# A change to a kernel

A Trainium2 kernel in Tile. Each change is traced through the code before it is run; then its result is given, and at the end why.

## The inputs

The reference program's inputs, by name, type and shape:

~~~text
L0_attn_hidden_states: float32 [4, 256, 512]
L0_attn_Wq: float32 [512, 512]
L0_attn_Wk: float32 [128, 512]
L0_attn_Wv: float32 [128, 512]
L0_attn_Wo: float32 [512, 512]
L0_ffn_w_gate: float32 [8, 170, 64]
L0_ffn_w_up: float32 [8, 170, 64]
L0_ffn_w_down: float32 [8, 64, 170]
L1_attn_Wq: float32 [512, 512]
L1_attn_Wk: float32 [512, 512]
L1_attn_Wv: float32 [512, 512]
L1_attn_Wo: float32 [512, 512]
L1_ffn_qweight: int32 [64, 512]
L1_ffn_qzeros: int32 [4, 64]
L1_ffn_scales: float16 [4, 512]
L1_ffn_g_idx: int32 [512]
L1_ffn_bias: float16 [512]
L2_attn_Wq: float32 [512, 512]
L2_attn_Wk: float32 [512, 128]
L2_attn_Wv: float32 [512, 128]
L2_attn_Wo: float32 [512, 512]
L2_ffn_w1: float32 [1792, 512]
L2_ffn_w1_scale: float32 [14, 4]
L2_ffn_w3: float32 [1792, 512]
L2_ffn_w3_scale: float32 [14, 4]
L2_ffn_w2: float32 [512, 1792]
L2_ffn_w2_scale: float32 [4, 14]
L3_attn_Wq: float32 [512, 512]
L3_attn_Wk: float32 [512, 128]
L3_attn_Wv: float32 [512, 128]
L3_attn_Wo: float32 [512, 512]
L3_ffn_U1: float32 [512, 128]
L3_ffn_V1: float32 [128, 2752]
L3_ffn_U2: float32 [1376, 128]
L3_ffn_V2: float32 [128, 512]
L3_ffn_b1: float32 [2752]
L3_ffn_b2: float32 [512]
~~~

## The kernel

This version passes the check below. Parts that the changes do not touch are left out, as marked.

~~~python
import math
from contextlib import ExitStack
import numpy as np
import concourse.bass as bass
import concourse.tile as tile
from concourse import mybir
from concourse.masks import make_identity
F32 = mybir.dt.float32
F32R = mybir.dt.float32r
BF16 = mybir.dt.bfloat16
F16 = mybir.dt.float16
I32 = mybir.dt.int32
# ... lines 13 to 17 left out
P = 128
D = 512
NB = 4
S = 256
NH = 32
# ... lines 23 to 26 left out
KROWS = 105
# ... lines 28 to 84 left out
def prep(inp):
    f = {k: np.asarray(v) for k, v in inp.items()}
    wall, where = [], {}
    def add(name, arr):
        where[name] = (sum(a.shape[0] for a in wall), arr.shape[0])
        wall.append(np.ascontiguousarray(arr, dtype=arr.dtype))
# ... lines 91 to 129 left out
    wd = f["L0_ffn_w_down"]
# ... lines 131 to 133 left out
        for i, d0, n in segs:
# ... lines 135 to 165 left out
    sd = np.zeros((P, 11, 8), np.float32)
    for t, segs in enumerate(L0_TILES):
        row = 0
        for i, d0, n in segs:
# ... lines 170 to 172 left out
    rowc = np.zeros((9, 2, S), np.float32)
    for j, cut in enumerate(CUTS):
        rowc[j, 0] = (np.arange(S) < cut)
        rowc[j, 1] = np.where(np.arange(S) >= cut, -BIG, 0.0)
# ... lines 177 to 181 left out
    a["shz"] = np.tile((np.arange(8) * 4).astype(np.int32), (4, 64))
    a["gid"] = np.arange(4, dtype=np.float32).reshape(4, 1)
# ... lines 184 to 186 left out
    return a, where
class Builder:
    def __init__(self, ctx, tc, A, where, out, nlayers=4):
        self.tc, self.nc, self.A, self.where, self.out = tc, tc.nc, A, where, out
        self.ctx = ctx
# ... lines 192 to 198 stand in the diff
        self.ps = pool("ps", space=PSUM)
        self.dr = pool("dr", space=DRAM)
    def uid(self, s):
        self.n += 1
        return f"{s}_{self.n}"
    def t(self, tag, shape, dtype, bufs):
        return self.sb.tile(shape, dtype, tag=tag, name=self.uid(tag), bufs=bufs)
    def p(self, tag, bufs, shape=(P, 512), dtype=F32):
# ... lines 207 to 226 stand in the diff
        nc.vector.tensor_copy(self.identb, self.ident)
# ... lines 228 to 285 stand in the diff
        nc.gpsimd.tensor_tensor(dst[:, 1, :], src, dst[:, 0, :], ALU.subtract)
    def wtile(self):
        return self.t("w", [P, 2, 512], F32R, self.NW)
    def piece(self, name, j, scale=None):
# ... lines 290 to 296 stand in the diff
                st.rearrange("p (a b) -> p a b", a=4),
                st.rearrange("p (a b) -> p a b", a=4),
                scale.unsqueeze(2).broadcast_to([P, 4, 128]),
                ALU.mult,
            )
        w = self.wtile()
        self.split(w, st)
        return w
    def mac(self, out, lw, rw, first, last):
# ... lines 306 to 313 left out
    def norm(self, b, xs):
        nc = self.nc
        mv = self.t("mv", [P, 2, 2], F32, 2)
        for i in range(2):
            st6 = self.t("st6", [P, 6], F32, 2)
            nc.vector.bn_stats(st6, xs[i])
            nc.vector.bn_aggr(mv[:, i, :], st6)
        v = self.t("nv", [P, 2], F32, 2)
        y = self.t("ny", [P, 2], F32, 2)
        z = self.t("nz", [P, 2], F32, 2)
        nc.vector.tensor_scalar(v, mv[:, :, 1], EPS, None, ALU.add)
        yi = y.bitcast(I32)
        nc.vector.tensor_scalar(yi, v.bitcast(I32), 1, None, ALU.logical_shift_right)
        nc.vector.tensor_scalar(yi, yi, -1.0, float(0x5F3759DF), ALU.mult, ALU.add)
        for _ in range(3):
            nc.vector.tensor_tensor(z, y, y, ALU.mult)
            nc.vector.scalar_tensor_tensor(z, z, -0.5, v, ALU.mult, ALU.mult)
            nc.vector.scalar_tensor_tensor(y, z, 1.5, y, ALU.add, ALU.mult)
        xT = self.xT[b // 2]
        for i in range(2):
            xn = self.fwork()
            nc.vector.tensor_scalar(xn, xs[i], mv[:, i, 0:1], y[:, i : i + 1], ALU.subtract, ALU.mult)
            pt = self.mm()
            for kt in range(4):
                nc.tensor.transpose(pt[:, kt * P : (kt + 1) * P], xn[:, kt * P : (kt + 1) * P], self.ident)
            sl = slice((b % 2) * S + i * P, (b % 2) * S + (i + 1) * P)
            pt3 = pt.rearrange("p (k t) -> p k t", k=4)
            nc.scalar.copy(xT[:, 0, :, sl], pt3)
            nc.vector.tensor_tensor(xT[:, 1, :, sl], pt3, xT[:, 0, :, sl], ALU.subtract)
    def xt(self, pair, kt, sl=slice(0, 512)):
        return (self.xT[pair][:, 0, kt, sl], self.xT[pair][:, 1, kt, sl])
    @staticmethod
    def wk(w, kt):
# ... lines 347 to 353 stand in the diff
        else:
            ti = 2 if layer == 2 else 0
            cos = self.rope[:, ti, :]
            sin = self.rope[:, ti + 1, :]
            ps3 = ps.rearrange("p (b s) -> p b s", b=2)
            q3 = q.rearrange("p (b s) -> p b s", b=2)
            t2 = self.fwork()
            t23 = t2.rearrange("p (b s) -> p b s", b=2)
            nc.vector.tensor_tensor(q3, ps3, cos[:, None, :].broadcast_to([P, 2, S]), ALU.mult)
            nc.vector.tensor_tensor(t23[0:64], ps3[64:128], sin[64:128, None, :].broadcast_to([64, 2, S]), ALU.mult)
            nc.vector.tensor_tensor(t23[64:128], ps3[0:64], sin[0:64, None, :].broadcast_to([64, 2, S]), ALU.mult)
            nc.vector.tensor_tensor(q, q, t2, ALU.add)
        nc.scalar.copy(pr[:, 0, :], q)
        nc.gpsimd.tensor_tensor(q, q, pr[:, 0, :], ALU.subtract)
        nc.vector.tensor_copy(pr[:, 1, :], q)
        nc.vector.tensor_tensor(pr[:, 2, :], q, pr[:, 1, :], ALU.subtract)
        for b in range(2):
            nc.sync.dma_start(dst[b], pr[:, :, b * S : (b + 1) * S])
    def project(self, layer, pair, W):
        nc = self.nc
        nk = 4 if layer == 1 else 1
        qd = self.dr.tile([3, P, 2, 4, S], BF16, tag="qd", name=self.uid("qd"), bufs=2)
        kd = self.dr.tile([2, nk, 3, P, S], BF16, tag=f"kd{nk}", name=self.uid("kd"), bufs=2)
        for kind, n in (("k", nk), ("q", 4)):
            for r in range(n):
                ps = self.mm()
                for kt in range(4):
                    self.mac(ps, self.wk(W[kind][r], kt), self.xt(pair, kt), kt == 0, kt == 3)
                if kind == "q":
                    dst = [qd[:, :, b, r, :].rearrange("c p s -> p c s") for b in range(2)]
                else:
                    dst = [kd[b, r].rearrange("c p s -> p c s") for b in range(2)]
                self.parts(layer, ps, dst)
        if layer != 1:
            ps = self.mm()
            for kt in range(4):
                self.mac(ps, self.wk(W["v"][0], kt), self.xt(pair, kt), kt == 0, kt == 3)
            vt = self.fwork()
            nc.scalar.copy(vt, ps)
            for b in (2 * pair, 2 * pair + 1):
# ... lines 394 to 400 stand in the diff
            if layer != 1:
                nc.tensor.transpose(pv[:, 0:P], vt[:, bb * S + kt * P : bb * S + (kt + 1) * P], self.ident)
                pv5 = pv[:, 0:P].rearrange("p (h c d) -> p h c d", h=2, d=16)
                for h in range(2):
                    nc.scalar.copy(V[0][:, kt, h, :, 16 * h : 16 * h + 16], pv5[:, h])
            else:
                tok = slice(bb * S + kt * P, bb * S + (kt + 1) * P)
                for k4 in range(4):
                    w = W["v"][k4]
                    self.mac(pv, self.xt(b // 2, k4, tok), (w[:, 0, :], w[:, 1, :]), k4 == 0, k4 == 3)
                pv5 = pv.rearrange("p (t h c d) -> p t h c d", t=4, h=2, d=16)
                for t in range(4):
                    for h in range(2):
                        nc.scalar.copy(V[t][:, kt, h, :, 16 * h : 16 * h + 16], pv5[:, t, h])
    class Unit:
        pass
    def unit_load(self, layer, b, rh, qd, kd):
        nc = self.nc
        u = self.Unit()
# ... lines 420 to 428 stand in the diff
                        u.K[r][p0 : p0 + 16 * n].rearrange("p g s -> p (g s)"),
                        src[None].broadcast_to([n, 16, 8 * S]),
                    )
        for p0, n in ((0, 3), (48, 2), (80, 1)):
            nc.sync.dma_start(
                u.Q[p0 : p0 + 16 * n],
                qd[0:n, :, bb, 2 * rh : 2 * rh + 2].rearrange("c (d g) r s -> (c d) g r s", g=8),
            )
        return u
    def unit_max(self, u):
        nc = self.nc
        Q, K, causal = u.Q, u.K, u.causal
        m = self.t("m", [P, 2, 16], F32, 2)
        kr0 = KROWS - 3
        for qt in range(2):
            nkey = P if (causal and qt == 0) else S
            nh = 512 // nkey
            for h0 in range(0, 16, nh):
                ps = self.sc()
                for j in range(nh):
                    g, r = divmod(h0 + j, 2)
# ... lines 450 to 456 stand in the diff
                    )
                ps3 = ps.rearrange("p (h k) -> p h k", k=nkey)
                if causal:
                    for i in range(4):
                        k0 = nkey - P + i * 32
# ... lines 462 to 479 left out
        for qt in range(2):
# ... lines 481 to 484 left out
    def unit_values(self, u):
        nc = self.nc
        Q, K, V, causal = u.Q, u.K, u.V, u.causal
# ... lines 488 to 504 left out
        for half in range(2):
# ... lines 506 to 538 left out
            else:
                for tt in range(2):
                    pts = []
                    for c in range(4):
# ... lines 543 to 553 left out
                        yield
                    for kt in range(2):
                        for c in range(4):
                            avmm(
                                c,
                                av[half][:, tt * S : (tt + 1) * S],
                                V[2 * u.rh + tt][:, kt, half, c, :],
                                pts[c][:, kt * S : (kt + 1) * S],
                                kt == 0,
                                kt == 1,
                            )
        num = self.work()
        nc.scalar.copy(num, av[0])
        rc = self.t("rc", [P, 16, 2], F32, 2)
        for half in range(2):
            sums = self.work()
            nc.vector.transpose(sums, av[half])
            d4 = sums.rearrange("p (b h s) -> p b h s", b=16, h=2)
            nc.vector.reciprocal(rc[:, :, half : half + 1], d4[:, :, 1 - half, 0:1])
        nc.vector.copy_predicated(num, self.hmask.broadcast_to([P, 512]), av[1])
        rx = self.work()
        nc.vector.tensor_copy(
            rx.rearrange("p (b h s) -> p b h s", b=16, h=2), rc.unsqueeze(3).broadcast_to([P, 16, 2, 16])
        )
        rt = self.work()
        nc.vector.transpose(rt, rx)
        nc.vector.tensor_tensor(num, num, rt, ALU.mult)
# ... lines 581 to 619 stand in the diff
            w = W["o"][r]
            self.mac(ps, (lhs(r, 0), lhs(r, 1)), (w[:, 0, :], w[:, 1, :]), r == 0, r == 3)
        s_out(qt, ps)
    def gated(self, pg, pu, tscale, bg=None, bu=None):
        nc = self.nc
        th = self.fwork()
        h = self.fwork()
        if bg is None:
            nc.scalar.activation(th, pg, AF.Tanh, scale=tscale)
            nc.vector.scalar_tensor_tensor(h, th, 1.0, pg, ALU.add, ALU.mult)
            nc.vector.tensor_tensor(h, h, pu, ALU.mult)
        else:
            nc.scalar.activation(th, pg, AF.Tanh, scale=tscale, bias=bg[1])
            z = self.fwork()
            nc.scalar.activation(z, pg, AF.Identity, bias=bg[0])
            nc.vector.scalar_tensor_tensor(h, th, 1.0, z, ALU.add, ALU.mult)
            nc.vector.scalar_tensor_tensor(h, pu, bu, h, ALU.add, ALU.mult)
        hs = self.t("hs", [P, 2, 512], F32R, self.NH)
        self.split(hs, h)
        return hs
    def silu_inplace(self, i):
        nc = self.nc
# ... lines 642 to 648 stand in the diff
            for tt in range(4):
                i = pair * 4 + tt
                ps = self.mm()
                n = len(wd)
                for j in range(n):
                    h = hs[pair][j]
                    sl = slice(tt * P, (tt + 1) * P)
                    self.mac(ps, (h[:, 0, sl], h[:, 1, sl]), wd[j], j == 0, j == n - 1)
                if chunk_first:
                    nc.scalar.activation(self.f[i], ps, AF.Copy if isinstance(cf, float) else AF.Identity, scale=cf)
                else:
# ... lines 660 to 665 stand in the diff
        for i in range(q):
            b = a + (n - a) // (q - i)
            out.append(range(a, b))
            a = b
        return out
    def ffn0(self):
        nc, A = self.nc, self.A
        ones = self.c.tile([P, P], F32, tag="ones", name="ones")
        nc.vector.memset(ones, 1.0)
        base = {}
        thr = self.c.tile([P, 3, 3], F32, tag="thr", name="thr")
        acc = self.t("acc3", [P, 6], F32, 1)
        nc.vector.memset(acc, 0.0)
        raw = {}
        for n, name in enumerate(("wg0", "wu0", "wd0s")):
            halves = []
            rows = 64 if n < 2 else P
            for i in range(2 if n < 2 else 1):
                r = self.wtile().bitcast(F32).rearrange("p a b -> p (a b)")[:, :680]
                nc.sync.dma_start(r, A[name][:, i * 680 : i * 680 + 680])
                nc.vector.tensor_reduce(
                    acc[:rows, 2 * n + i : 2 * n + i + 1], r[:rows], AX.X, ALU.add, apply_absolute_value=True
                )
                halves.append(r)
            pt = self.mm()
            nc.vector.tensor_tensor(acc[:, 2 * n : 2 * n + 1], acc[:, 2 * n : 2 * n + 1], acc[:, 2 * n + 1 : 2 * n + 2], ALU.add)
            nc.tensor.matmul(pt[:, 0:1], ones, acc[:, 2 * n : 2 * n + 1], start=True, stop=True)
            nc.vector.tensor_scalar(thr[:, n, 0:1], pt[:, 0:1], 1.0 / 87040.0, None, ALU.mult)
            nc.vector.tensor_scalar(thr[:, n, 1:2], thr[:, n, 0:1], 0.5, None, ALU.mult)
            nc.vector.tensor_scalar(thr[:, n, 2:3], thr[:, n, 0:1], -0.5, None, ALU.mult)
            if n < 2:
                for r in halves:
                    for c0 in (0, 340):
                        a = self.fwork()[:, :340]
                        rr = r[:, c0 : c0 + 340]
                        nc.vector.tensor_scalar(a, rr, thr[:, n, 2:3], None, ALU.is_lt)
                        nc.vector.scalar_tensor_tensor(rr, rr, thr[:, n, 1:2], a, ALU.is_gt, ALU.subtract)
                base[n] = [r.rearrange("p (j o) -> p j o", o=170) for r in halves]
        cf = self.c.tile([P, 1], F32, tag="cf0", name="cf0")
        nc.vector.tensor_tensor(cf, thr[:, 0, 0:1], thr[:, 1, 0:1], ALU.mult)
        nc.vector.scalar_tensor_tensor(cf, cf, 0.25, thr[:, 2, 0:1], ALU.mult, ALU.mult)
        chunks = self.chunks(11, self.CH)
        for ci, ch in enumerate(chunks):
            wd, hs = [], [[], []]
            for t in ch:
                w = self.wtile()
                for n in range(2):
                    wv = w[:, n, :].rearrange("p (k m) -> p k m", k=4)
                    row = 0
                    for k, d0, cnt in L0_TILES[t]:
                        for kt in range(4):
                            jj = (2 * kt) ^ k
                            nc.scalar.activation(
                                wv[:, kt, row : row + cnt],
                                base[n][jj // 4][:, jj % 4, d0 : d0 + cnt],
                                AF.Identity,
                                scale=self.sgn[:, kt * 8 + k : kt * 8 + k + 1],
# ... lines 723 to 729 stand in the diff
                    st3, st3, self.sgn[:, 32 + t * 8 : 40 + t * 8].unsqueeze(2).broadcast_to([P, 8, 64]), ALU.mult
                )
                a = self.fwork()
                nc.vector.tensor_scalar(a, st, thr[:, 2, 2:3], None, ALU.is_lt)
                if len(wd) % 2 == 0:
                    wd2 = self.wtile()
                d = wd2[:, len(wd) % 2, :]
                nc.vector.scalar_tensor_tensor(d, st, thr[:, 2, 1:2], a, ALU.is_gt, ALU.subtract)
                wd.append((d[:nrow],))
                for pair in range(2):
                    pg, pu = self.mm(), self.mm()
                    for kt in range(4):
                        self.mac(pg[:nrow], (w[:, 0, kt * P : kt * P + nrow],), self.xt(pair, kt), kt == 0, kt == 3)
                    for kt in range(4):
                        self.mac(pu[:nrow], (w[:, 1, kt * P : kt * P + nrow],), self.xt(pair, kt), kt == 0, kt == 3)
                    th = self.fwork()
                    h = self.fwork()
                    nc.scalar.activation(th[:nrow], pg[:nrow], AF.Tanh, scale=thr[:nrow, 0, 1:2])
                    nc.vector.scalar_tensor_tensor(h[:nrow], th[:nrow], 1.0, pg[:nrow], ALU.add, ALU.mult)
                    nc.vector.tensor_tensor(h[:nrow], h[:nrow], pu[:nrow], ALU.mult)
# ... lines 750 to 761 stand in the diff
        zii = zi.bitcast(I32)[:4]
        nc.vector.tensor_tensor(
            zii.rearrange("p (a b) -> p a b", b=8),
            qz.unsqueeze(2).broadcast_to([4, 64, 8]),
            shzi[:4].rearrange("p (a b) -> p a b", b=8),
# ... lines 767 to 773 stand in the diff
        nc.vector.tensor_copy(zs[:, 1, :], s16)
        gi = self.fwork().bitcast(I32)[:4]
        nc.sync.dma_start(gi, A["gi"].broadcast_to([4, 512]))
        gf = self.fwork()[:4]
        gn = self.fwork()[:4]
        nc.vector.tensor_copy(gf, gi)
        nc.vector.tensor_scalar(gn, gf, 0.0, 4.0, ALU.is_lt, ALU.mult)
        nc.vector.tensor_tensor(gf, gf, gn, ALU.add)
# ... lines 782 to 799 stand in the diff
            )
            nc.vector.tensor_tensor(qii, qii, shq.broadcast_to([P, 512]), ALU.logical_shift_right)
            nc.vector.tensor_scalar(qii, qii, 15, None, ALU.bitwise_and)
            pz, psc = self.mm(), self.mm()
            nc.tensor.matmul(pz, oh[:, kt * P : (kt + 1) * P], zs[:, 0, :], start=True, stop=True)
            nc.tensor.matmul(psc, oh[:, kt * P : (kt + 1) * P], zs[:, 1, :], start=True, stop=True)
            qf = self.fwork()
            nc.vector.tensor_copy(qf, qii)
            nc.vector.tensor_tensor(qf, qf, pz, ALU.subtract)
            w16 = self.fwork().bitcast(F16)[:, :512]
            nc.vector.tensor_tensor(w16, qf, psc, ALU.mult)
            if kt % 2 == 0:
                w2 = self.wtile()
            w = w2[:, kt % 2, :]
            nc.vector.tensor_copy(w, w16)
            ws.append(w)
        for i in range(8):
# ... lines 817 to 825 stand in the diff
        nc.sync.dma_start(
            sc.rearrange("p a b c -> p (a b c)"),
            A["s2"].rearrange("a b c -> (a b c)")[None, :].broadcast_to([P, 168]),
        )
        chunks = self.chunks(14, self.CH)
        for ci, ch in enumerate(chunks):
            hs, wd = [[], []], []
            for ft in ch:
                w1 = self.piece("w13", 2 * ft, sc[:, 0, ft, :])
                w3 = self.piece("w13", 2 * ft + 1, sc[:, 1, ft, :])
                for pair in range(2):
                    pg, pu = self.mm(), self.mm()
                    for kt in range(4):
                        self.mac(pg, self.wk(w1, kt), self.xt(pair, kt), kt == 0, kt == 3)
# ... lines 840 to 857 stand in the diff
            ps = self.mm()
            for kt in range(4):
                self.mac(ps, self.wk(u1, kt), self.xt(pair, kt), kt == 0, kt == 3)
            t = self.t("hs", [P, 2, 512], F32R, self.NH)
# ... lines 862 to 868 stand in the diff
        for ci, ch in enumerate(chunks):
            hs = [[], []]
            for ft in ch:
                if ft % 2 == 0:
                    v1 = self.piece("fv1", ft // 2)
                o = (ft % 2) * 2
                for pair in range(2):
                    pg, pu = self.mm(), self.mm()
                    self.mac(pg, self.wk(v1, o), pr[pair], True, True)
                    self.mac(pu, self.wk(v1, o + 1), pr[pair], True, True)
# ... lines 879 to 884 stand in the diff
                ps = self.mm()
                for j, ft in enumerate(ch):
                    h = hs[pair][j]
                    self.mac(ps, self.wk(u2, ft % 4), (h[:, 0, :], h[:, 1, :]), j == 0, j == len(ch) - 1)
                if ci == 0:
                    nc.scalar.copy(zt[pair], ps)
                else:
                    nc.vector.tensor_tensor(zt[pair], ps, zt[pair], ALU.add)
        v2 = self.piece("fv2", 0)
        for pair in range(2):
            z = self.t("at", [P, 2, 512], F32R, 2)
            self.split(z, zt[pair])
            for tt in range(4):
                i = pair * 4 + tt
# ... lines 899 to 959 stand in the diff
    arrays, where = prep(inputs)
    nc = _bacc.Bacc("TRN2", target_bir_lowering=False, num_devices=1)
    A, feed = {}, {}
    for k, v in arrays.items():
        v = np.ascontiguousarray(v)
        feed[f"in_{k}_dram"] = v
        A[k] = nc.dram_tensor(f"in_{k}_dram", v.shape, mybir.dt.from_np(v.dtype), kind="ExternalInput").ap()
    out = nc.dram_tensor("out_0_dram", (1024, 512), F32, kind="ExternalOutput").ap()
    with tile.TileContext(nc) as tc, ExitStack() as ctx:
        Builder(ctx, tc, A, where, out).run()
    r = _run(nc, [feed], core_ids=[0])
    return r.results[0]["out_0_dram"].reshape(4, 256, 512)
~~~

## The check

Each version is built for the chip and then run in the instruction-level simulator with its race detector on. The run must end, and the outputs must be finite and agree with the reference within bounds. A version can fail by a data race, a semaphore race, a deadlock, NaN or inf, wrong values, a read of memory that it has not written, or a refusal by the build. The simulator fills memory that was never written with NaN and refuses most reads of bytes that still belong to an earlier tile. Tile gives a tile its slot at its first write; tiles of one tag take their slots in the order in which the code first writes them, while other ready work may be reordered; a deadlock over slots is found when the kernel is built.

## Change 1, to the kernel above

~~~diff
--- before.py
+++ after.py
@@ -192,7 +192,9 @@
         self.nl = nlayers
         self.n = 0
         self.nu = 0
-        self.NW, self.NP, self.NWK, self.NH, self.CH, self.NFK, self.NX, self.NAT = 10, 6, 4, 5, 2, 4, 2, 2
+        self.NW, self.NP, self.NWK, self.NH, self.CH, self.NFK, self.NX, self.NAT = 10, 6, 4, 5, 2, 4, 3, 2
+        self.NST, self.NPR = 2, 2
+        self.PORTION = [[14] * 5, [8] * 5, [15] * 5, [6] * 5]
         pool = lambda name, bufs=1, **k: ctx.enter_context(tc.tile_pool(name=name, bufs=bufs, **k))
         self.c = pool("const")
         self.sb = pool("sb")
@@ -207,20 +209,16 @@
         return self.ps.tile(list(shape), dtype, tag=tag, name=self.uid(tag), bufs=bufs)
     def work(self):
         return self.t("wk", [P, 512], F32, self.NWK)
-    def xtile(self):
-        return self.t("xw", [P, 2, D], F32, self.NX)
     def fwork(self):
         return self.t("fk", [P, 512], F32, self.NFK)
     def sc(self):
         return self.p("sc", 3)
     def mm(self):
         return self.p("mm", 3)
+    def ct(self, name, shape, dtype=F32):
+        return self.c.tile(shape, dtype, tag=name, name=name)
     def consts(self):
-        nc, c, A = self.nc, self.c, self.A
-        def ct(name, shape, dtype=F32):
-            return c.tile(shape, dtype, tag=name, name=name)
-        self.xd = [A["x"]] + [self.dr.tile([1024, D], F32, tag=f"xd{i}", name=f"xd{i}", bufs=1) for i in range(3)]
-        self.sd = [self.dr.tile([1024, D], F32, tag=f"sd{i}", name=f"sd{i}", bufs=1) for i in range(4)]
+        nc, A, ct = self.nc, self.A, self.ct
         self.ident = ct("ident", [P, P])
         make_identity(nc, self.ident)
         self.identb = ct("identb", [P, P], BF16)
@@ -228,58 +226,38 @@
         self.rope = ct("rope", [P, 4, S])
         nc.sync.dma_start(self.rope, A["rope"])
         self.m32 = ct("m32", [32, 128], BF16)
-        st = self.t("st", [P, 512], F32, 2)
+        st = self.t("st", [P, 512], F32, self.NST)
         nc.sync.dma_start(st[:32, :128], A["m32"])
         nc.vector.tensor_copy(self.m32, st[:32, :128])
         self.hmask = ct("hmask", [P, 1], I32)
         nc.sync.dma_start(self.hmask, A["hmask"])
-        rowc = self.t("st", [P, 512], F32, 2)
+        rowc = self.t("st", [P, 512], F32, self.NST)
         nc.sync.dma_start(rowc[:KROWS, :], A["rowc"])
-        self.NQ = 2
-        self.Q = [ct(f"Q{i}", [P, 8, 2, S], BF16) for i in range(self.NQ)]
-        self.Kc = [ct(f"K{i}", [P, 8, S], BF16) for i in range(2)]
-        self.Vc = [ct(f"V{i}", [P, 2, 2, 4, 32], F32) for i in range(4)]
-        for i in range(self.NQ):
+        self.kc = [self.dr.tile([9, 8 * S], BF16, tag=f"kc{i}", name=f"kc{i}", bufs=1) for i in range(2)]
+        for i in range(2):
+            r = self.t("pr", [P, 8, S], BF16, self.NPR)
+            if i == 1:
+                nc.vector.memset(rowc[96:102, S:], 0.0)
+            nc.vector.tensor_copy(r[96:105], rowc[96:105, None, S:].broadcast_to([9, 8, S]))
+            nc.sync.dma_start(self.kc[i], r[96:105].rearrange("p g s -> p (g s)"))
+        self.Q = [ct(f"Q{i}", [P, 8, 2, S], BF16) for i in range(2)]
+        for q in self.Q:
             nc.vector.tensor_copy(
-                self.Q[i][96:105].rearrange("p g r s -> p (g r) s"),
-                rowc[96:105, None, 0:S].broadcast_to([9, 16, S]),
+                q[96:105].rearrange("p g r s -> p (g r) s"), rowc[96:105, None, 0:S].broadcast_to([9, 16, S])
             )
-        for v in self.Vc:
+        self.Vs = [ct(f"V{i}", [P, 2, 2, 4, 32], F32) for i in range(8)]
+        for v in self.Vs:
             nc.gpsimd.memset(v, 1.0)
-        self.krows(self.Kc, True, rowc)
         self.sgn = ct("sgn", [P, 120])
         nc.sync.dma_start(self.sgn, A["sgn"])
-        self.epsz = ct("epsz", [P, 1])
-        nc.vector.memset(self.epsz, 0.0)
-    def krows(self, tiles, causal, rowc=None):
-        nc = self.nc
-        if rowc is None:
-            rowc = self.t("st", [P, 512], F32, 2)
-            nc.sync.dma_start(rowc[:KROWS, :], self.A["rowc"])
-        if not causal:
-            nc.vector.memset(rowc[96:102, S:], 0.0)
-        for k in tiles:
-            nc.vector.tensor_copy(k[96:105], rowc[96:105, None, S:].broadcast_to([9, 8, S]))
-    def kv(self, layer):
-        nc = self.nc
-        if layer != 1:
-            if layer == 2:
-                self.krows(self.Kc, True)
-            self.K = lambda b, rh: [self.Kc[b % 2]] * 2
-            self.V = lambda b: [self.Vc[b]] * 4
-            return
-        ex = [self.t("hs", [P, 2, 512], F32R, self.NH) for _ in range(4)]
-        k2 = [e.bitcast(BF16).rearrange("p a (g s) -> p (a g) s", s=S) for e in ex[:2]]
-        v2 = []
-        for e in ex[2:]:
-            e = e.bitcast(F32)
-            nc.gpsimd.memset(e, 1.0)
-            v2 += [e[:, a, :].rearrange("p (k h c d) -> p k h c d", k=2, h=2, c=4) for a in range(2)]
-        self.krows(self.Kc + k2, False)
-        ks = [self.Kc, k2]
-        vs = [self.Vc, v2]
-        self.K = lambda b, rh: ks[rh]
-        self.V = lambda b: vs[b % 2]
+    def ktile(self, causal):
+        k = self.t("K", [P, 8, S], BF16, 4)
+        self.nc.sync.dma_start(k[96:105].rearrange("p g s -> p (g s)"), self.kc[0 if causal else 1])
+        return k
+    def V(self, layer, b):
+        if layer == 1:
+            return self.Vs[4 * (b % 2) : 4 * (b % 2) + 4]
+        return [self.Vs[(b + 4) % 8 if layer == 2 else b]] * 4
     def split(self, dst, src):
         nc = self.nc
         nc.scalar.copy(dst[:, 0, :], src)
@@ -290,7 +268,7 @@
         nc = self.nc
         i0, n = self.where[name]
         assert j < n
-        st = self.t("st", [P, 512], F32, 2)
+        st = self.t("st", [P, 512], F32, self.NST)
         nc.sync.dma_start(st, self.A["wall"][i0 + j])
         if scale is not None:
             nc.vector.tensor_tensor(
@@ -347,7 +325,7 @@
         return (w[:, 0, kt * P : (kt + 1) * P], w[:, 1, kt * P : (kt + 1) * P])
     def parts(self, layer, ps, dst):
         nc = self.nc
-        pr = self.t("pr", [P, 3, 512], BF16, 2)
+        pr = self.t("pr", [P, 8, S], BF16, self.NPR)[:, 0:6, :].rearrange("p (c b) s -> p c (b s)", c=3)
         q = self.fwork()
         if layer == 1:
             nc.scalar.copy(q, ps)
@@ -394,7 +372,7 @@
                 self.values(layer, b, W, vt)
         return qd, kd
     def values(self, layer, b, W, vt):
-        nc, V = self.nc, self.V(b)
+        nc, V = self.nc, self.V(layer, b)
         bb = b % 2
         for kt in range(2):
             pv = self.sc()
@@ -420,9 +398,14 @@
         u.layer, u.b, u.rh, u.causal = layer, b, rh, layer != 1
         bb = b % 2
         self.nu += 1
-        u.Q, u.K, u.V = self.Q[self.nu % self.NQ], self.K(b, rh), self.V(b)
-        if rh == 0 or not u.causal:
-            for r in range(1 if u.causal else 2):
+        u.Q, u.V = self.Q[self.nu % 2], self.V(layer, b)
+        if rh == 1 and u.causal:
+            u.K = self.lastK
+        else:
+            n = 1 if u.causal else 2
+            u.K = [self.ktile(u.causal) for _ in range(n)] * (3 - n)
+            self.lastK = u.K
+            for r in range(n):
                 for p0, part, n in ((0, 0, 3), (48, 1, 2), (80, 2, 1)):
                     src = kd[bb, 0 if u.causal else 2 * rh + r, part].rearrange("(d g) s -> d (g s)", g=8)
                     nc.sync.dma_start(
@@ -450,7 +433,7 @@
                     nc.tensor.matmul(
                         ps[:, j * nkey : (j + 1) * nkey],
                         Q[0:kr0, g, r, qt * P : (qt + 1) * P],
-                        K[r][0:kr0, g, 0:nkey],
+                        K[r % len(K)][0:kr0, g, 0:nkey],
                         start=True,
                         stop=not causal,
                         skip_group_check=True,
@@ -581,39 +564,6 @@
         u.at = self.t("at", [P, 2, 512], F32R, self.NAT)
         self.split(u.at, num)
         yield
-    def attention(self, layer, units, W, s_out, between):
-        def both(ga, gb):
-            a = b = True
-            while a or b:
-                if b:
-                    b = next(gb, 0) is None
-                if a:
-                    a = next(ga, 0) is None
-        live = {}
-        def load(n):
-            if n < len(units):
-                b, rh = units[n]
-                if n in between:
-                    between[n]()
-                live[n] = self.unit_load(layer, b, rh, *self.scratch[b // 2])
-        load(0)
-        load(1)
-        for _ in self.unit_max(live[0]):
-            pass
-        for n in range(len(units)):
-            b, rh = units[n]
-            nxt = self.unit_max(live[n + 1]) if n + 1 < len(units) else iter(())
-            both(nxt, self.unit_values(live[n]))
-            load(n + 2)
-            if rh == 1:
-                att = [live[n - 1].at, live[n].at]
-                for qt in range(2):
-                    self.oproj(
-                        W,
-                        qt,
-                        lambda r, hl: att[r // 2][:, hl, (r % 2) * S + qt * P : (r % 2) * S + (qt + 1) * P],
-                        lambda q, ps: s_out(b, q, ps),
-                    )
     def oproj(self, W, qt, lhs, s_out):
         ps = self.sc()
         for r in range(4):
@@ -642,7 +592,6 @@
         th = self.fwork()
         nc.scalar.activation(th, self.f[i], AF.Tanh)
         nc.vector.scalar_tensor_tensor(self.f[i], th, 1.0, self.f[i], ALU.add, ALU.mult)
-        self.combine(i)
     def down(self, hs, wd, chunk_first, chunk_last, cf):
         nc = self.nc
         for pair in range(2):
@@ -660,6 +609,7 @@
                     nc.vector.scalar_tensor_tensor(self.f[i], ps, cf, self.f[i], ALU.mult, ALU.add)
                 if chunk_last:
                     self.silu_inplace(i)
+                yield
     def chunks(self, n, k):
         q = -(-n // k)
         out, a = [], 0
@@ -723,7 +673,7 @@
                             )
                         row += cnt
                     nrow = row
-                st = self.t("st", [P, 512], F32, 2)
+                st = self.t("st", [P, 512], F32, self.NST)
                 nc.sync.dma_start(st, A["wd0"][t])
                 st3 = st.rearrange("p (k o) -> p k o", k=8)
                 nc.vector.tensor_tensor(
@@ -750,12 +700,13 @@
                     h2 = self.t("hs", [P, 2, 512], F32R, self.NH)
                     self.split(h2[:nrow], h[:nrow])
                     hs[pair].append(h2[:nrow])
-            self.down(hs, wd, ci == 0, ci == len(chunks) - 1, cf)
+                    yield
+            yield from self.down(hs, wd, ci == 0, ci == len(chunks) - 1, cf)
     def ffn1(self):
         nc, A = self.nc, self.A
         qz = self.fwork().bitcast(I32)[:4, :64]
         nc.sync.dma_start(qz, A["qz"])
-        shz = self.t("st", [P, 512], F32, 2)
+        shz = self.t("st", [P, 512], F32, self.NST)
         shzi = shz.bitcast(I32)
         nc.sync.dma_start(shzi[:4], A["shz"])
         zi = self.fwork()
@@ -767,7 +718,7 @@
             ALU.logical_shift_right,
         )
         nc.vector.tensor_scalar(zii, zii, 15, None, ALU.bitwise_and)
-        zs = self.wtile()[:4]
+        zs = self.t("hs", [P, 2, 512], F32R, self.NH)[:4]
         nc.vector.tensor_scalar(zs[:, 0, :], zii, 1.0, None, ALU.add)
         s16 = self.fwork().bitcast(F16)[:4, :512]
         nc.sync.dma_start(s16, A["sc1"])
@@ -782,18 +733,18 @@
         nc.vector.tensor_scalar(gf, gf, 0.0, 3.0, ALU.max, ALU.min)
         gid = self.t("gid", [4, 1], F32, 1)
         nc.sync.dma_start(gid, A["gid"])
-        ohb = self.wtile()
+        ohb = self.t("hs", [P, 2, 512], F32R, self.NH)
         oh = ohb[:4, 0, :]
         nc.vector.tensor_scalar(oh, gf, gid, None, ALU.is_equal)
         shq = self.t("shq", [P, 1], I32, 1)
         nc.sync.dma_start(shq, A["shq"])
-        bias = self.wtile().bitcast(F32)[:, 1, :]
+        bias = self.fwork()
         b16 = self.fwork().bitcast(F16)[:, :512]
         nc.sync.dma_start(b16, A["bias1"].broadcast_to([P, 512]))
-        nc.vector.tensor_copy(bias, b16)
+        nc.vector.tensor_scalar(bias, b16, 0.5, None, ALU.mult)
         ws = []
         for kt in range(4):
-            qi = self.t("st", [P, 512], F32, 2)
+            qi = self.t("st", [P, 512], F32, self.NST)
             qii = qi.bitcast(I32)
             nc.sync.dma_start(
                 qii, A["qw"][kt * 16 : kt * 16 + 16, None, :].broadcast_to([16, 8, 512])
@@ -817,9 +768,9 @@
             ps = self.mm()
             for kt in range(4):
                 self.mac(ps, self.xt(i // 4, kt, slice((i % 4) * P, (i % 4 + 1) * P)), (ws[kt],), kt == 0, kt == 3)
-            nc.vector.tensor_tensor(self.f[i], ps, bias, ALU.add)
-            nc.gpsimd.tensor_scalar(self.f[i], self.f[i], 0.5, None, ALU.mult)
+            nc.vector.scalar_tensor_tensor(self.f[i], ps, 0.5, bias, ALU.mult, ALU.add)
             self.silu_inplace(i)
+            yield
     def ffn2(self):
         nc, A = self.nc, self.A
         sc = self.c.tile([P, 3, 14, 4], F32, tag="s2", name="s2")
@@ -840,18 +791,20 @@
                     for kt in range(4):
                         self.mac(pu, self.wk(w3, kt), self.xt(pair, kt), kt == 0, kt == 3)
                     hs[pair].append(self.gated(pg, pu, 0.5))
+                    yield
             for ft in ch:
                 w2 = self.piece("w2", ft, sc[:, 2, ft, :])
                 wd.append((w2[:, 0, :], w2[:, 1, :]))
-            self.down(hs, wd, ci == 0, ci == len(chunks) - 1, 0.25)
+            yield from self.down(hs, wd, ci == 0, ci == len(chunks) - 1, 0.25)
     def ffn3(self):
         nc, A = self.nc, self.A
         b1 = self.c.tile([P, 2, 12], F32, tag="b1", name="b1")
         nc.sync.dma_start(b1.rearrange("p a b -> p (a b)"), A["b1"])
         b1h = self.c.tile([P, 12], F32, tag="b1h", name="b1h")
         nc.vector.tensor_scalar(b1h, b1[:, 0, :], 0.5, None, ALU.mult)
-        b2 = self.wtile().bitcast(F32)[:, 0, :]
+        b2 = self.fwork()
         nc.sync.dma_start(b2, A["b2"].broadcast_to([P, 512]))
+        nc.gpsimd.tensor_scalar(b2, b2, 0.5, None, ALU.mult)
         u1 = self.piece("fu1", 0)
         pr = []
         for pair in range(2):
@@ -862,7 +815,7 @@
             nc.scalar.copy(t[:, 0, :], ps)
             nc.vector.tensor_tensor(t[:, 1, :], ps, t[:, 0, :], ALU.subtract)
             pr.append((t[:, 0, :], t[:, 1, :]))
-        ztt = self.wtile().bitcast(F32)
+        ztt = self.t("hs", [P, 2, 512], F32R, self.NH).bitcast(F32)
         zt = [ztt[:, i, :] for i in range(2)]
         chunks = self.chunks(11, self.CH)
         chunks = [range(0, 2), range(2, 4), range(4, 6), range(6, 8), range(8, 10), range(10, 11)]
@@ -879,6 +832,7 @@
                     hs[pair].append(
                         self.gated(pg, pu, 0.5, (b1[:, 0, ft : ft + 1], b1h[:, ft : ft + 1]), b1[:, 1, ft : ft + 1])
                     )
+                    yield
             if ci % 2 == 0:
                 u2 = self.piece("fu2", ci // 2)
             for pair in range(2):
@@ -899,61 +853,115 @@
                 ps = self.mm()
                 sl = slice(tt * P, (tt + 1) * P)
                 self.mac(ps, (z[:, 0, sl], z[:, 1, sl]), (v2[:, 0, :], v2[:, 1, :]), True, True)
-                nc.vector.scalar_tensor_tensor(self.f[i], ps, 0.5, b2, ALU.mult, ALU.add)
-                nc.gpsimd.tensor_scalar(self.f[i], self.f[i], 0.5, None, ALU.mult)
+                nc.vector.scalar_tensor_tensor(self.f[i], ps, 0.25, b2, ALU.mult, ALU.add)
                 self.silu_inplace(i)
+                yield
+    def xtile(self):
+        return self.t("xw", [P, D], F32, self.NX)
     def run(self):
         nc = self.nc
+        self.xd = [self.A["x"]] + [
+            self.dr.tile([1024, D], F32, tag=f"xd{i}", name=f"xd{i}", bufs=1) for i in range(3)
+        ]
+        self.sd = [self.dr.tile([1024, D], F32, tag=f"sd{i}", name=f"sd{i}", bufs=1) for i in range(4)]
         self.consts()
-        self.xT = [self.c.tile([P, 2, 4, 512], F32R, tag=f"xT{i}", name=f"xT{i}") for i in range(2)]
-        self.f = [self.c.tile([P, 512], F32, tag=f"f{i}", name=f"f{i}") for i in range(8)]
-        last = self.nl - 1
+        self.xT = [self.ct(f"xT{i}", [P, 2, 4, 512], F32R) for i in range(2)]
+        self.f = [self.ct(f"f{i}", [P, 512]) for i in range(8)]
+        nl, last = self.nl, self.nl - 1
         for b in range(4):
             xs = []
             for i in range(2):
-                xw = self.xtile()[:, 0, :]
+                xw = self.xtile()
                 nc.sync.dma_start(xw, self.xd[0][(2 * b + i) * P : (2 * b + i + 1) * P, :])
                 xs.append(xw)
             self.norm(b, xs)
-        for l in range(self.nl):
-            self.xs = {}
-            def s_out(b, qt, ps):
-                i = 2 * b + qt
+        Ws = [{} for _ in range(nl)]
+        scratch = {}
+        self.xs = {}
+        ready = [False] * nl
+        def load(l, kind):
+            n = self.where[f"{kind}{l}"][1]
+            Ws[l][kind] = [self.piece(f"{kind}{l}", j) for j in range(n)]
+        def proj(l, pair):
+            if pair == 0 or l == 1:
+                for kind in "kqv" if l != 1 else "kq":
+                    load(l, kind)
+            if l == 1 and pair == 0:
+                load(l, "v")
+            scratch[l, pair] = self.project(l, pair, Ws[l])
+        def combine(l, i, ps=None):
+            xw = self.xtile()
+            rows = slice(i * P, (i + 1) * P)
+            nc.sync.dma_start(xw, self.xd[l][rows, :])
+            t = self.fwork()
+            if ps is None:
+                nc.sync.dma_start(t, self.sd[l][rows, :])
+                nc.gpsimd.tensor_tensor(t, t, self.f[i], ALU.mult)
+            else:
+                nc.vector.tensor_tensor(t, ps, self.f[i], ALU.mult)
+            nc.gpsimd.tensor_tensor(xw, xw, t, ALU.add)
+            dst = self.out if l == last else self.xd[l + 1]
+            nc.sync.dma_start(dst[rows, :], xw)
+            self.xs[i] = xw
+            if l < last and i % 2 == 1:
+                self.norm(i // 2, [self.xs[i - 1], self.xs[i]])
+        def s_out(l, i, ps):
+            if ready[l]:
+                combine(l, i, ps)
+            else:
                 t = self.work()
                 nc.scalar.copy(t, ps)
                 nc.sync.dma_start(self.sd[l][i * P : (i + 1) * P, :], t)
-            def combine(i):
-                xw = self.xtile()
-                nc.sync.dma_start(xw[:, 0, :], self.xd[l][i * P : (i + 1) * P, :])
-                nc.sync.dma_start(xw[:, 1, :], self.sd[l][i * P : (i + 1) * P, :])
-                nc.gpsimd.tensor_tensor(xw[:, 1, :], xw[:, 1, :], self.f[i], ALU.mult)
-                nc.gpsimd.tensor_tensor(xw[:, 0, :], xw[:, 0, :], xw[:, 1, :], ALU.add)
-                dst = self.out if l == last else self.xd[l + 1]
-                nc.sync.dma_start(dst[i * P : (i + 1) * P, :], xw[:, 0, :])
-                self.xs[i] = xw[:, 0, :]
-                if l < last and i % 2 == 1:
-                    self.norm(i // 2, [self.xs[i - 1], self.xs[i]])
-            self.combine = combine
-            self.kv(l)
-            W = {}
-            self.scratch = [None, None]
-            def proj(pair):
-                if pair == 0 or l == 1:
-                    for kind in "kqv" if l != 1 else "kq":
-                        n = self.where[f"{kind}{l}"][1]
-                        W[kind] = [self.piece(f"{kind}{l}", j) for j in range(n)]
-                self.scratch[pair] = self.project(l, pair, W)
-                if pair == 0:
-                    for kind in "vo" if l == 1 else "o":
-                        W[kind] = [self.piece(f"{kind}{l}", j) for j in range(4)]
-            def vals(b):
-                if l == 1:
-                    self.values(l, b, W, None)
-            proj(0)
-            vals(0)
-            between = {2: lambda: (proj(1), vals(1)), 4: lambda: vals(2), 6: lambda: vals(3)}
-            self.attention(l, [(b, rh) for b in range(4) for rh in range(2)], W, s_out, between)
-            (self.ffn0, self.ffn1, self.ffn2, self.ffn3)[l]()
+        def both(ga, gb):
+            a = b = True
+            while a or b:
+                if b:
+                    b = next(gb, 0) is None
+                if a:
+                    a = next(ga, 0) is None
+        units = [(l, b, rh) for l in range(nl) for b in range(4) for rh in range(2)]
+        live = {}
+        def load_unit(n):
+            if n < len(units):
+                l, b, rh = units[n]
+                live[n] = self.unit_load(l, b, rh, *scratch[l, b // 2])
+        ffn = None
+        proj(0, 0)
+        load_unit(0)
+        load_unit(1)
+        for _ in self.unit_max(live[0]):
+            pass
+        for n, (l, b, rh) in enumerate(units):
+            k = n % 8
+            nxt = self.unit_max(live[n + 1]) if n + 1 < len(units) else iter(())
+            if l == 1 and rh == 0:
+                self.values(1, b, Ws[1], None)
+            both(nxt, self.unit_values(live[n]))
+            if k == 0:
+                proj(l, 1)
+                load(l, "o")
+                ffn = (self.ffn0, self.ffn1, self.ffn2, self.ffn3)[l]()
+            if k < 5:
+                for _ in range(self.PORTION[l][k]):
+                    next(ffn, None)
+            if k == 5:
+                for _ in ffn:
+                    pass
+                ready[l] = True
+                for i in range(4):
+                    combine(l, i)
+            if rh == 1:
+                att = [live[n - 1].at, live[n].at]
+                for qt in range(2):
+                    self.oproj(
+                        Ws[l],
+                        qt,
+                        lambda r, hl: att[r // 2][:, hl, (r % 2) * S + qt * P : (r % 2) * S + (qt + 1) * P],
+                        lambda q, ps: s_out(l, 2 * b + q, ps),
+                    )
+            if k == 6 and l < last:
+                proj(l + 1, 0)
+            load_unit(n + 2)
 def kernel(**inputs):
     import concourse.bacc as _bacc
     from concourse.bass_utils import run_bass_kernel_spmd as _run
~~~

### Trace

1. The diff, in order.
   - Constants: NX 2→3, new NST=2, NPR=2 and PORTION.
   - `xtile` shrinks from [P,2,D] to [P,D]. `xd` and `sd` move to `run`.
   - `consts`: DRAM tiles `kc0`, `kc1`; Q stays at two; `Vs` is eight const tiles, was four; `epsz` goes. The two const K tiles become tag "K" with 4 bufs.
   - `V(layer, b)` indexes `Vs`.
   - `parts`: tag "pr" becomes [P,8,S] BF16, was [P,3,512].
   - `unit_load`/`unit_max`: `u.K`, `lastK`, `K[r % len(K)]`.
   - `attention` moves into `run`. The FFNs become generators.
   - ffn1: `zs`, `ohb` move from "w" to "hs", `bias` to "fk", with 0.5 folded in. ffn3: `b2` to "fk", `ztt` to "hs".
   - `run`: one pipeline over 32 units, with `combine`, `ready` and `proj(l + 1, 0)` at k==6.

2. K rows. `kc[0]` is written from `rowc[96:105]` before `memset(rowc[96:102, S:], 0.0)`, which precedes the second copy. Tile tracks that order. `ktile` fills partitions 96–104, and the three loads fill 0–47, 48–79 and 80–95. So all 105 rows are written under the name that `unit_max` reads.

3. K slots. In layer 1 each unit takes 2 tiles. `load_unit(n + 2)` follows the code of unit n, so units n+1 and n+2 hold 2+2=4 of 4. Causal units share one tile through `lastK`. The inner `n` shadows the outer only after `range(n)` was evaluated. Closed.

4. Does `proj(2, 0)`, called at k==6 of layer 1, destroy V for unit 15? Layer 1, b=3 uses `Vs[4:8]`. `proj(2, 0)` writes b=0 to index 4 and b=1 to index 5. Unit 14 has rh=0 and reads `V[2 * u.rh + tt]`, which is indices 4 and 5, earlier in the code. Unit 15 has rh=1 and reads indices 6 and 7. `proj(2, 1)` writes those after unit 15. Layer 3 uses 0–3 while layer 2 uses 4–7. The ones columns survive because each write covers only `16 * h : 16 * h + 16`.

5. xT and DRAM scratch. `combine` for i=0..3 runs at k==5, after the FFN is drained, and rewrites `xT[0]`. `values(1, b)` at k=6 reads the b=3 half of `xT[1]`, while norm(2) rewrote the b=2 half. `sd` rows 0–511 are written by units 1 and 3 before they are read. Loads from the second pair's qd and kd end at n=5's `load_unit`. These orders hold.

6. Slots of "w", NW=10. At `proj(1, 0)` four `o0` tiles live; k takes 4, q takes 2, and q2 waits for k0, whose readers need no later w tile. Later 4 v + 4 o + 2 ffn1 = 10. ffn0 holds 4 o + 4 base + 1 w + 1 wd2 = 10, and the next w waits only for the pg/pu matmuls. No cycle appears.

7. "hs" in ffn3, NH=5. From chunk 1, two `pr` tiles and `ztt` leave 2 slots for four h tiles. Does the third h deadlock? It needs the first's release, which comes with the j=0 matmul of pair 0. That matmul needs a third "mm" bank beside the second ft's pg and pu, and there are 3. In "fk", `b2`, the blocked h, th and z fill 4, and the last h waits for the blocked one. The j=0 matmul needs none of them, so ready work can go ahead and release the slot. It closes, tightly.

8. "at" tag. `z` for pair 0 is first written at the 23rd `next`, in k=3, with at_2 and at_3 holding both slots. Their readers, the `oproj` matmuls of k=3, come later in code but need only sc and w tiles. So they can go first. Pair 1's `z` comes in k=4 after pair 0's matmuls. No cycle.

9. Space. The growth is K +8192, Vs +8192, pr +2048, xw −2048: +16384 bytes per partition. The Trainium skill's SBUF page gives 224 KiB active, about 208 KiB usable after the descriptor scratch: 212992 bytes.

10. Most of the printed tags, in bytes per partition before padding:
   - w 10×4096=40960; wk 8192; hs 20480; fk 8192; xw 6144; at 8192; st 4096; pr 8192: 104448.
   - K 16384, Q 16384, Vs 16384, xT 32768, f 16384: 98304, running total 202752.
   - rope 4096, ident 512, identb 256, m32 256, sgn 480: 208352.
   - ones 512, s2 672, m 256, rc 256: 210048.
   - norm's small tiles 128; b1, b1h, thr, acc3, hmask, cf0 about 212, all before padding: about 210388.
   About 2604 bytes remain.

11. The `pts` tiles are allocated in left-out lines, presumably with NP=6. The printed `pts[c][:, kt * S : (kt + 1) * S]` makes each 512 wide. The kt loop is outer and c is inner, so four live together. Even at 2 bytes per element that is 4096, giving about 214484, above 212992. At 4 bytes, matching F32 V, with six buffers, it is 12288, giving about 222676. The same sum before the change is about 206292, which fits. Could `pts` lie in a counted tag? The separate NP speaks against it, but the allocation line is left out.

12. Weighing. The new dataflow closes: the riskiest accesses, `Vs[4]`/`Vs[5]` under unit 15 and the hs slots in ffn3, have closing lines. The space sum does not close: the extra 16384 bytes carry the pools past the 208 KiB limit, and that would be met first, at build. The doubt is the exact reserve the builder keeps, since the sum stays under 224 KiB. The forecast is a refusal for lack of space.

Verdict before the run: the build refuses it (chance of passing: 36 in 100).

### Result

The version was refused by the build.

~~~text
ValueError: Not enough space for pool "sb" with 132.28125 kb per partition, max_allocated=0 in MemoryType.SB. There was 120.9375 kb per partition left
  Pool allocated at kernel.py:198
  line 976, in kernel: with tile.TileContext(nc) as tc, ExitStack() as ctx:
~~~

## Trying a fix

Steps 9 to 12 found this fault. The message's 132.28125 kb asked for by pool "sb", against 120.9375 kb left, puts the overshoot at 11.34375 kb, or 11616 bytes per partition. A repair must free at least that much without taking the four K slots or ten w slots needed.

~~~diff
--- before.py
+++ after.py
@@ -193,6 +193,6 @@
         self.n = 0
         self.nu = 0
-        self.NW, self.NP, self.NWK, self.NH, self.CH, self.NFK, self.NX, self.NAT = 10, 6, 4, 5, 2, 4, 3, 2
-        self.NST, self.NPR = 2, 2
+        self.NW, self.NP, self.NWK, self.NH, self.CH, self.NFK, self.NX, self.NAT = 10, 6, 4, 5, 2, 4, 2, 2
+        self.NST, self.NPR = 1, 1
         self.PORTION = [[14] * 5, [8] * 5, [15] * 5, [6] * 5]
         pool = lambda name, bufs=1, **k: ctx.enter_context(tc.tile_pool(name=name, bufs=bufs, **k))
@@ -224,6 +224,4 @@
         self.identb = ct("identb", [P, P], BF16)
         nc.vector.tensor_copy(self.identb, self.ident)
-        self.rope = ct("rope", [P, 4, S])
-        nc.sync.dma_start(self.rope, A["rope"])
         self.m32 = ct("m32", [32, 128], BF16)
         st = self.t("st", [P, 512], F32, self.NST)
@@ -332,6 +330,8 @@
         else:
             ti = 2 if layer == 2 else 0
-            cos = self.rope[:, ti, :]
-            sin = self.rope[:, ti + 1, :]
+            cs = self.fwork().rearrange("p (a s) -> p a s", a=2)
+            nc.sync.dma_start(cs, self.A["rope"][:, ti : ti + 2, :])
+            cos = cs[:, 0, :]
+            sin = cs[:, 1, :]
             ps3 = ps.rearrange("p (b s) -> p b s", b=2)
             q3 = q.rearrange("p (b s) -> p b s", b=2)
~~~

NPR=1 frees 4096 bytes, NST=1 and NX=2 free 2048 each, and streaming two rope rows through "fk" frees 4096 in "const": 12288 against 11616, leaving 672. One st suffices because pieces fill w tiles in order; two xw tiles serve one norm; cs, q and t2 fit four fk slots. The remaining risk is a deadlock that the space error hid, above all the tight hs, fk and mm chain of ffn3. A pass is likelier than not. Chance of passing: 71 in 100.

The patched version passed the check.

The run confirms that the freed bytes let "sb" fit and that the lower counts pass; the patched version was not run on a chip. The patch cures the fault for the check. It gives up the change's third "xw" buffer, the second buffers of "st" and "pr", and the resident `rope`, now reloaded in each `parts` call outside layer 1. No hunk was tested alone. The ffn3 slot chain closed in this run.

## Why change 1 failed

A tag costs its buffers times its largest tile, and pools that live together share what the Trainium skill's SBUF page leaves usable per partition. Before the change the K tiles sat in "const", "pr" was narrower and `Vs` had four tiles, so the pools fitted. The larger `Vs` filled the 8192 bytes that the two K tiles left in "const", and the four-buffer K tag added 16384 bytes to "sb", where the wider "pr" and the smaller "xw" cancel. That growth is more than the overshoot of 11616 bytes.

On a chip. The build refuses this version, so no program exists and nothing reaches a chip.

The trace in hindsight. Steps 9 to 11 decided it. Step 9's "+16384 bytes per partition" recounts for the tags that it names; the removed `epsz` gives back only 32 bytes, padding included. Step 10's "About 2604 bytes remain" leaves out padding and the printed `gid` and `shq`, a few hundred bytes, so the tag likely sized by `NP` decides. Step 11 rested on left-out lines and a guess; its 12288 for six F32 buffers fits the message, which leaves about 1660 bytes more for other left-out tags or padding. The result settles the doubt in step 12 over the reserve: left space plus the printed const tiles (88892 before padding) comes to about 212,700, close to the about 208 KiB of the page. The failing version did not run, so its result says nothing of the orders in steps 3 to 8; the patched version ran with the same K, w, hs and at counts and passed.

To carry over. When a change adds buffers or tiles or enlarges a tag's largest tile, add up buffers times largest tile over all the SBUF pools that live together, against the about 208 KiB usable, and bound the left-out tags from their buffer counts and printed slices.
